# A change to a kernel

A Trainium2 kernel in raw Bass. Each change is traced through the code before it is run; then its result is given, and at the end why.

## The inputs

From the reference program:

~~~python
kernel_name = 'mk_flamingo_gated_d2_seqx_r8_370c61'
~~~

The reference program's inputs, by name, type and shape:

~~~text
x: float32 [64, 64, 128]
ctx_1024: float32 [64, 64, 128]
g_xattn: float32 [2]
g_ffn: float32 [2]
L0_xattn_wq_w: float32 [128, 128]
L0_xattn_wq_b: float32 [128]
L0_xattn_wk_w: float32 [128, 128]
L0_xattn_wk_b: float32 [128]
L0_xattn_wv_w: float32 [128, 128]
L0_xattn_wv_b: float32 [128]
L0_xattn_wo_w: float32 [128, 128]
L0_xattn_wo_b: float32 [128]
L0_ffn_Wg: float32 [128, 8]
L0_ffn_W1: float32 [8, 128, 256]
L0_ffn_W2: float32 [8, 128, 256]
L0_ffn_W3: float32 [8, 256, 128]
L1_xattn_w_sim: float32 [384]
L1_xattn_b_sim: float32 [1]
L1_xattn_W_qv: float32 [512, 128]
L1_xattn_b_qv: float32 [128]
L1_ffn_Wg: float32 [8, 128]
L1_ffn_bg: float32 [8]
L1_ffn_W1: float32 [8, 64, 128]
L1_ffn_W2: float32 [8, 128, 64]
~~~

## The kernel

This version passes the check below. Parts that the changes do not touch are left out, as marked.

~~~python
from contextlib import ExitStack
import numpy as np
import concourse.bass as bass
from concourse import mybir
F32 = mybir.dt.float32
BF16 = mybir.dt.bfloat16
U32 = mybir.dt.uint32
ACT = mybir.ActivationFunctionType
ALU = mybir.AluOpType
AX = mybir.AxisListType.X
P = 128
D = 128
L = 64
NH = 16
DH = D // NH
NG = 4
HG = NH // NG
E = 8
HID = 256
R = 64
SCALING = 2.0
TOKENS = 64 * L
EPS = 1e-5
REGION = TOKENS + P
NB = 2 * TOKENS // P + E
WRITTEN = {1: "a_x", 2: "c_sum", 3: "c_x"}
WRITES = {1: 1, 2: 2, 3: 1}
FAR = -1e30
CH = TOKENS // P
UA = CH // 2
# ... lines 31 to 34 left out
C_ID, C_KM, C_VM, C_IO, C_BI, C_UP, C_RG, C_TR, C_J = 0, 128, 132, 134, 142, 144, 272, 280, 344
C_N = C_J + NB
R_BO, R_BQV, R_BG, R_BS = 0, 128, 256, 264
R_N = 265
# ... lines 39 to 57 left out
def flamingo(nc, x, ctx_tok, ctx_t, wq, wk, wv, wo, cols, rows, gates, consts, far,
             f0_wg, f0_w12, f0_w3, wqv, f1_wg, f1_w1, f1_w2, out):
    with ExitStack() as stack:
        def sb(name, shape, dt=F32):
            return stack.enter_context(nc.sbuf_tensor(name, shape, dt))
        def sem(name):
            return stack.enter_context(nc.semaphore(name))
# ... lines 65 to 80 left out
        bqs = sb("bqs", [P, 1])
# ... lines 82 to 84 left out
        xn = sb("xn", [P, 2, 4, D])
        cT = sb("cT", [P, 2, 4 * P])
        ctk = sb("ctk", [P, 2, 4, D])
        xT = sb("xT", [P, 2, 4 * P])
        QT = sb("QT", [P, NG, 2 * P])
        Kb = sb("Kb", [P, HG, 2 * P])
        Vb = sb("Vb", [P, 2, 4, NH // 2, 18])
        Pr = sb("Pr", [P, 2, NG, 512])
        PT = sb("PT", [P, NG, 512])
        mx = sb("mx", [P, NG, 8])
        rec = sb("rec", [P, NH, 2])
        att = sb("att", [P, 2 * D])
        attT = sb("attT", [P, 2 * P])
        f0g_s = sb("f0g_s", [P, E])
# ... lines 99 to 107 left out
        xr = sb("xr", [P, 2, 2, D])
        upb = sb("upb", [P, P], BF16)
        onb = sb("onb", [P, P], BF16)
        chosen = sb("chosen", [P, 2, E], BF16)
        run = sb("run", [P, E])
        pos = sb("pos", [P, 2, E])
# ... lines 114 to 174 left out
        bank = [stack.enter_context(nc.psum_tensor(f"bank{i}", [P, 512], F32)) for i in range(8)]
        sent = nc.dram_tensor("sent", (E * REGION + E * P, D), F32, kind="Internal").ap()
        done = nc.dram_tensor("done", (NB * P, D), F32, kind="Internal").ap()
# ... lines 178 to 180 left out
        ld_cT = [sem(f"ld_cT{i}") for i in range(2)]
# ... lines 182 to 190 left out
        def S(name):
            if name not in names:
                names[name] = sem(name)
            return names[name]
        START_AT_ONE = {
# ... lines 196 to 199 left out
        }
        def start_at_one(eng, which):
            for name in START_AT_ONE[which]:
                eng.sem_inc(S(name), 1)
# ... lines 204 to 206 left out
        ctx_v = ctx_tok.rearrange("(t p) c -> p t c", p=P)
        def wait_alone(eng, semaphore, value):
            if not isinstance(value, int):
                eng.compute_val(value)
            eng.wait_ge(ld_small, 80)
            eng.wait_ge(semaphore, value)
        def skewed(eng, units, first, ahead, body):
            turns = (units - first - ahead) // 2
            with eng.Fori(0, turns) as i:
                for s in range(2):
                    body(i * 2 + (first + s), s, ahead)
            for u in range(first + 2 * turns, units):
                body(u, (u - first) % 2, units - 1 - u)
        def blocks(eng, step):
            for t in range(8):
                step(t, t % 4, t, 4)
            with eng.Fori(0, NB // 4 - 2) as i:
                for q in range(4):
                    step(i * 4 + (8 + q), q, 8, 4)
            for t in range(NB, NB + 3):
                step(t, t % 4, 8, NB - 1 - t)
        @block.sync
        def _(sp):
# ... lines 230 to 234 left out
            for i in range(4):
                sp.dma_start(xs[:, 8 * i:8 * i + 8, :], x_v[:, 8 * i:8 * i + 8, :]).then_inc(ld_x[i], 16)
                if i == 0:
                    for s in range(2):
                        sp.dma_start(cT[:, s, 0:2 * P], ctx_t[:, 2 * P * s:2 * P * (s + 1)]).then_inc(ld_cT[s], 16)
            with sp.Fori(0, UA // 2 - 1) as i:
                u = i * 2
                for s in range(2):
                    sp.wait_ge(S("a_qk"), u + (s + 1))
                    sp.dma_start(cT[:, s, 0:2 * P], ctx_t[:, bass.ds((u + (s + 2)) * (2 * P), 2 * P)]).then_inc(ld_cT[s], 16)
            sp.wait_ge(fill, 10)
            for e in range(E):
# ... lines 247 to 255 left out
            def b_load(t, k):
                r = sp.value_load(table[0:1, 1, bass.ds(t, 1)], min_val=0, max_val=E * REGION + (E - 1) * P)
                sp.dma_start(xb[:, k, :], sent[bass.ds(r, P), :]).then_inc(ld_b[k], 16)
            def b_store(t, k):
                sp.wait_ge(S("b_ys"), t + 1)
                sp.dma_start(done[bass.ds(t * P, P), :], yb[:, k, :]).then_inc(st_b[k], 16)
# ... lines 262 to 272 left out
                    b_store(i * 4 + (8 + k - 6), (k + 2) % 4)
            for t in range(NB - 6, NB):
                b_store(t, t % 4)
            sp.wait_ge(S("a_qk"), UA)
            for s in range(2):
                sp.dma_start(cT[:, s, :], ctx_t[:, 4 * P * s:4 * P * (s + 1)]).then_inc(ld_cC[s], 16)
                sp.dma_start(ctk[:, s], ctx_v[:, 4 * s:4 * s + 4, :]).then_inc(ld_cC[s], 16)
# ... lines 280 to 290 left out
        def _(pool):
            start_at_one(pool, "gpsimd")
            for c, value in enumerate((EPS, 1.0, -0.5, float(np.e))):
                nc.gpsimd.memset(half[:, c:c + 1], value).then_inc(fill, 1)
            nc.gpsimd.memset(ones[:], 1.0).then_inc(fill, 1)
            nc.gpsimd.memset(wv_eo[:], 0.0).then_inc(fill, 1)
            nc.gpsimd.memset(zero[:], 0.0).then_inc(fill, 1)
            nc.gpsimd.memset(onb[:], 1.0).then_inc(fill, 1)
            nc.gpsimd.memset(chosen[:], 0.0).then_inc(fill, 1)
            nc.gpsimd.memset(QT[:], 0.0).then_inc(fill, 1)
# ... lines 301 to 308 left out
            def rstd(k, u, n):
                pool.wait_ge(S(f"mv{k}"), 1 + u * n + n)
                h = k % 2
                nc.gpsimd.tensor_tensor(ve[:, h, 0:n], mv[:, h, 0:n, 1], half[:, 0:1].to_broadcast([P, n]), ALU.add).then_inc(S(f"ve{k // 3}"), 1)
                pool.wait_ge(S(f"ve{k // 3}"), stats_units[k] + u + 1)
                nc.gpsimd.tensor_copy(ln[:, bass.ds(u * n, n), 0], mv[:, h, 0:n, 0])
                nc.gpsimd.tensor_tensor(ln[:, bass.ds(u * n, n), 1], ve[:, h, 0:n], half[:, 2:3].to_broadcast([P, n]), ALU.pow).then_inc(S(f"ln{k}"), 1)
            def second_weight(k, u, n):
                pool.wait_ge(S("dif"), gated[k] + u + 1)
                nc.gpsimd.tensor_tensor(pe2[:, 0:n], half[:, 3:4].to_broadcast([P, n]), dif[:, 0:n], ALU.pow).then_inc(S("second"), 1)
            def send(u, s):
                wait_alone(pool, S("r_row"), u + 1)
                for k in range(2):
                    for c in range(2):
                        nc.gpsimd.indirect_dma_start(sent, bass.IndirectOffsetOnAxis(ap=rowu[:, s, 2 * k + c:2 * k + c + 1], axis=0),
                                                     xr[:, s, c, :], None).then_inc(sent_s[s], 16)
            def fetch(u, s):
                if not isinstance(u, int) or u >= 2:
                    wait_alone(pool, S("c_sum"), u * 2 - 1)
                nc.gpsimd.tensor_copy(gidx[:, s, :].rearrange("p (a j) -> p a j", a=2), back[:, bass.ds(u * 2, 2), :]).then_inc(S("c_idx"), 1)
                wait_alone(pool, S("c_idx"), u + 1)
                for j in range(8):
                    nc.gpsimd.indirect_dma_start(yg[:, s, j, :], None, done,
                                                 bass.IndirectOffsetOnAxis(ap=gidx[:, s, j:j + 1], axis=0)).then_inc(back_s[s], 16)
            with pool.Fori(0, U4) as u:
                rstd(0, u, 4)
            with pool.Fori(0, UA // 2) as i:
                for s in range(2):
                    rstd(1, i * 2 + s, 2)
                    second_weight(1, i * 2 + s, 2)
                    send(i * 2 + s, s)
            pool.wait_ge(S("back"), 1)
            for k in range(4):
                pool.wait_ge(st_b[k], 16 * (NB // 4))
            fetch(0, 0)
            fetch(1, 1)
# ... lines 345 to 359 left out
        def _(a):
# ... lines 361 to 364 left out
            nc.scalar.activation(tg[:], gate[:], ACT.Tanh).then_inc(prep_act, 1)
            nc.scalar.activation(bqs[:], colv[:, BQ:BQ + 1], ACT.Copy, scale=float(DH) ** -0.5).then_inc(prep_act, 1)
            def a_xts(u):
                a.wait_ge(S("a_xt"), u + 1)
                nc.scalar.activation(xT[:, 0, 0:2 * P], bank[4][:, 0:2 * P], ACT.Copy).then_inc(S("a_xts"), 1)
            def a_qks(u):
                a.wait_ge(S("a_qk"), u + 1)
                for g in range(NG):
                    rows_g = slice(32 * g, 32 * (g + 1))
                    nc.scalar.activation(QT[rows_g, g, :], bank[4][rows_g, 0:2 * P], ACT.Identity, bias=bqs[rows_g], scale=float(DH) ** -0.5)
                for j in range(HG):
                    last = nc.scalar.activation(Kb[:, j, :], bank[4][:, 2 * P:4 * P], ACT.Identity,
                                                bias=bkm[:, j:j + 1], scale=cst[:, C_KM + j:C_KM + j + 1])
                last.then_inc(S("a_qks"), 1)
            def a_exp(u, s, g):
                a.wait_ge(S("a_sub"), u * 4 + (g + 1))
                nc.scalar.activation(Pr[:, s, g, :], Pr[:, s, g, :], ACT.Exp).then_inc(S("a_exp"), 1)
            def a_pts(u, g):
                a.wait_ge(S("a_pt"), u * 4 + (g + 1))
                if g == 0:
                    a.wait_ge(S("a_pv"), 1 + u)
                nc.scalar.activation(PT[:, g, :], bank[6 + g % 2][:], ACT.Copy).then_inc(S("a_pts"), 1)
            def a_ats(u):
                a.wait_ge(S("a_at"), u + 1)
                nc.scalar.activation(attT[:], bank[4][:, 0:2 * P], ACT.Copy).then_inc(S("a_ats"), 1)
            a.wait_ge(prep, 3)
            a.wait_ge(fill, 10)
            a_xts(0)
            a_qks(0)
            for g in range(NG):
                a_exp(0, 0, g)
            def r_xts(v):
                a.wait_ge(S("r_xt"), v + 1)
                nc.scalar.activation(xT[:, 1, 0:2 * P], bank[6][:, 0:2 * P], ACT.Copy).then_inc(S("r_xts"), 1)
            def body_a(u, s, left):
                a_pts(u, 0)
                a_pts(u, 1)
                if left:
                    a_xts(u + 1)
                    a_qks(u + 1)
                a_pts(u, 2)
                a_pts(u, 3)
                if not isinstance(u, int) or u:
                    r_xts(u - 1)
                if left:
                    a_exp(u + 1, 1 - s, 0)
                    a_exp(u + 1, 1 - s, 1)
                a_ats(u)
                if left:
                    a_exp(u + 1, 1 - s, 2)
                    a_exp(u + 1, 1 - s, 3)
            body_a(0, 0, 2)
            body_a(1, 1, 2)
            skewed(a, UA, 2, 2, body_a)
            r_xts(UA - 1)
            def b_step(t, q, first, last):
                k = q % 2
                if last >= 0:
                    a.wait_ge(S("b_xt"), t + 1)
                    nc.scalar.activation(xbT[:, k, :], bank[k][:, 0:P], ACT.Copy).then_inc(S("b_xts"), 1)
                if first >= 1 and last >= -1:
                    a.wait_ge(S("b_hg"), t)
                    if first >= 3:
                        a.wait_ge(S("b_act"), t - 2)
                    nc.scalar.activation(sil[:, 1 - k, :], bank[3 - k][:, 0:HID], ACT.Silu).then_inc(S("b_sil"), 1)
                if first >= 2 and last >= -2:
                    a.wait_ge(S("b_at"), t - 1)
                    if first >= 4:
                        a.wait_ge(S("b_y"), t - 3)
                    nc.scalar.activation(aT[:, k], bank[4 + k][:, 0:2 * P].rearrange("p (j n) -> p j n", n=P), ACT.Copy).then_inc(S("b_ats"), 1)
            blocks(a, b_step)
            def c_xts(u, s):
                a.wait_ge(S("c_xt"), u + 1)
                nc.scalar.activation(xT[:, s, :], bank[0][:], ACT.Copy).then_inc(S("c_xts"), 1)
            def c_exp(u, s):
                a.wait_ge(S("c_nmx"), u + 1)
# ... lines 441 to 444 left out
            def c_bexp(u):
                a.wait_ge(S("c_bsub"), u + 1)
                nc.scalar.activation(brow[:], brow[:], ACT.Exp).then_inc(S("c_bexp"), 1)
            def c_pts(u):
                a.wait_ge(S("c_pt"), u + 1)
                nc.scalar.activation(PcT[:], bank[3][:], ACT.Copy).then_inc(S("c_pts"), 1)
            def c_hqs(u):
                a.wait_ge(S("c_hq"), u + 1)
                nc.scalar.activation(hqT[:], bank[4][:], ACT.Copy).then_inc(S("c_hqs"), 1)
# ... lines 454 to 465 left out
            def d_xts(u, s):
                a.wait_ge(S("d_xt"), u + 1)
                nc.scalar.activation(xT[:, s, :], bank[0][:], ACT.Copy).then_inc(S("d_xts"), 1)
# ... lines 469 to 490 left out
        def _(v):
# ... lines 492 to 502 left out
            nc.vector.tensor_copy(run[:], cst[:, C_RG:C_RG + E]).then_inc(S("r_run"), 1)
# ... lines 504 to 515 left out
            def stats(k, u, n):
                wait_alone(v, S(f"mv{k}"), 1 + u * n)
                if k:
                    wait_alone(v, S(WRITTEN[k]), 1 + (u + 1) * WRITES[k])
                for c in range(n):
                    nc.vector.bn_stats(stat[:, k % 2, c, :], xs[:, u * n + c, :]).then_inc(S(f"bn{k // 3}"), 1)
                wait_alone(v, S(f"ln{k}"), 1 + u)
                wait_alone(v, S(f"bn{k // 3}"), CH * (k % 3) + u * n + n)
                for c in range(n):
                    nc.vector.bn_aggr(mv[:, k % 2, c, :], stat[:, k % 2, c, :]).then_inc(S(f"mv{k}"), 1)
            def norm(u, n, dst, signal, k=0):
                if k:
                    v.wait_ge(S(f"ln{k}"), 2 + u)
                for c in range(n):
                    last = nc.vector.tensor_scalar(dst[:, c, :], xs[:, u * n + c, :], ln[:, u * n + c, 0:1],
                                                   ln[:, u * n + c, 1:2], ALU.subtract, ALU.mult)
                last.then_inc(S(signal), 1)
# ... lines 533 to 536 left out
            v.wait_ge(S("ln0"), 1 + U4)
            def a_vs(u, s):
                v.wait_ge(S("a_v"), u + 1)
                nc.vector.tensor_copy(Vb[:, s, :, :, 0:16],
                                      bank[5][:].rearrange("p (b h d) -> p b h d", b=4, d=16)).then_inc(S("a_vs"), 1)
            def a_sub(u, s, g):
                v.wait_ge(S("a_s"), u * 4 + (g + 1))
                sc = bank[g][:].rearrange("p (m k) -> p m k", k=L)
                nc.vector.tensor_reduce(mx[:, g, :], sc, AX, ALU.max).then_inc(S("a_max"), 1)
                v.wait_ge(S("a_max"), u * 4 + (g + 1))
                nc.vector.tensor_tensor(Pr[:, s, g, :].rearrange("p (m k) -> p m k", k=L), sc,
                                        mx[:, g, :].unsqueeze(2).to_broadcast([P, 8, L]), ALU.subtract).then_inc(S("a_sub"), 1)
            def a_nrm(u):
                v.wait_ge(S("a_pv"), 1 + u + 1)
                o = bank[5][:, 0:NH * 18].rearrange("p (m c) -> p m c", c=18)
                nc.vector.reciprocal(rec[:], o[:, :, 16:18]).then_inc(S("a_rec"), 1)
                v.wait_ge(S("a_rec"), u + 1)
                nc.vector.tensor_tensor(att[:].rearrange("p (m e d) -> p m e d", e=2, d=DH),
                                        o[:, :, 0:16].rearrange("p m (e d) -> p m e d", e=2),
                                        rec[:].unsqueeze(3).to_broadcast([P, NH, 2, DH]), ALU.mult).then_inc(S("a_nrm"), 1)
            def a_x(u):
                v.wait_ge(S("a_y"), u + 1)
                xu = xs[:, bass.ds(u * 2, 2), :] if not isinstance(u, int) else xs[:, 2 * u:2 * u + 2, :]
                nc.vector.tensor_tensor(xu, bank[4][:, 2 * P:4 * P].rearrange("p (c d) -> p c d", d=D), xu, ALU.add).then_inc(S("a_x"), 1)
                stats(1, u, 2)
            norm(0, 2, xn[:, 0], "a_ln")
            norm(1, 2, xn[:, 1], "a_ln")
            a_vs(0, 0)
            for g in range(NG):
                a_sub(0, 0, g)
            def choose(k, u, n, scores):
                one, all_n = gated[k] + u, gated[k] * 2 + u * n
                v.wait_ge(S("lgp"), one + 1)
                nc.vector.tensor_copy(lg[:, 0:n, :], scores).then_inc(S("lgs"), 1)
                wait_alone(v, S("lgs"), one + 1)
                for c in range(n):
                    nc.vector.max(top[:, c, :], lg[:, c, :]).then_inc(S("top"), 1)
                v.wait_ge(S("top"), all_n + n)
                nc.vector.tensor_tensor(dif[:, 0:n], top[:, 0:n, 1], top[:, 0:n, 0], ALU.subtract).then_inc(S("dif"), 1)
                for c in range(n):
                    nc.vector.max_index(idx[:, c, :], top[:, c, :], lg[:, c, :]).then_inc(S("idx"), 1)
                v.wait_ge(S("idx"), all_n + n)
                nc.vector.tensor_copy(idf[:, 0:n, :], idx[:, 0:n, :]).then_inc(S("idf"), 1)
                v.wait_ge(S("idf"), one + 1)
                for h in range(2):
                    nc.vector.tensor_tensor(oh[:, h, 0:n, :], iota.unsqueeze(1).to_broadcast([P, n, E]),
                                            idf[:, 0:n, h:h + 1].to_broadcast([P, n, E]), ALU.is_equal).then_inc(S("oh"), 1)
            def weigh(k, u, n, g, factor, w1, w2):
                one, two = gated[k] + u, gated[k] * 2 + u * 2
                v.wait_ge(S("second"), one + 1)
                nc.vector.tensor_scalar(den[:, 0:n], pe2[:, 0:n], 1.0, None, ALU.add).then_inc(S("den"), 1)
                v.wait_ge(S("den"), two + 1)
                nc.vector.reciprocal(den[:, 0:n], den[:, 0:n]).then_inc(S("den"), 1)
                v.wait_ge(S("den"), two + 2)
                nc.vector.tensor_scalar(w1, den[:, 0:n], tg[:, g:g + 1], factor, ALU.mult, ALU.mult).then_inc(S("w"), 1)
                v.wait_ge(S("w"), two + 1)
                nc.vector.tensor_tensor(w2, w1, pe2[:, 0:n], ALU.mult).then_inc(S("w"), 1)
            def r_ln(w, s):
                if not isinstance(w, int) or w >= 2:
                    v.wait_ge(sent_s[s], (w - s) * 32)
                norm(w, 2, xr[:, s], "r_ln", 1)
            def r_choose(w):
                choose(1, w, 2, bank[6][:, 2 * P:2 * P + 2 * E].rearrange("p (c e) -> p c e", e=E))
                v.wait_ge(S("oh"), w * 2 + 2)
                nc.vector.tensor_tensor(chosen[:], oh[:, 0, 0:2, :], oh[:, 1, 0:2, :], ALU.add).then_inc(S("r_m"), 1)
            def r_rows(w, s):
                v.wait_ge(S("r_rank"), w + 1)
                v.wait_ge(S("r_run"), w + 1)
                nc.vector.tensor_tensor(pos[:], bank[7][:, 0:2 * E].rearrange("p (c e) -> p c e", e=E),
                                        run[:].unsqueeze(1).to_broadcast([P, 2, E]), ALU.add).then_inc(S("r_pos"), 1)
                v.wait_ge(S("r_pos"), w + 1)
                nc.vector.tensor_tensor(run[:], bank[7][:, 2 * E:3 * E], run[:], ALU.add).then_inc(S("r_run"), 1)
                nc.vector.tensor_tensor(ohp[:], oh[:, :, 0:2, :], pos[:].unsqueeze(1).to_broadcast([P, 2, 2, E]), ALU.mult).then_inc(S("r_ohp"), 1)
                v.wait_ge(S("r_ohp"), w + 1)
                nc.vector.tensor_reduce(row[:], ohp[:].rearrange("p k c e -> p (k c) e"), AX, ALU.add).then_inc(S("r_red"), 1)
                v.wait_ge(S("r_red"), w + 1)
                nc.vector.tensor_copy(rowu[:, s, :], row[:]).then_inc(S("r_row"), 1)
                nc.vector.tensor_copy(kept_row[:, bass.ds(w, 1), :], row[:].unsqueeze(1)).then_inc(S("r_kept"), 1)
                nc.vector.tensor_copy(kept_e[:, bass.ds(w, 1), :].rearrange("p a (k c) -> p a k c", k=2),
                                      idf[:, 0:2, 0:2].rearrange("p c k -> p k c").unsqueeze(1)).then_inc(S("r_kept"), 1)
                weigh(1, w, 2, 2, 1.0, kept_w[:, bass.ds(w, 1), 0:2].rearrange("p a c -> p (a c)"),
                      kept_w[:, bass.ds(w, 1), 2:4].rearrange("p a c -> p (a c)"))
            def body_a(u, s, left):
                routed = not isinstance(u, int) or u
                if left:
                    a_vs(u + 1, 1 - s)
                if left >= 2:
                    norm(u + 2, 2, xn[:, s], "a_ln")
                if routed:
                    r_ln(u - 1, 1 - s)
                if left:
                    a_sub(u + 1, 1 - s, 0)
                    a_sub(u + 1, 1 - s, 1)
                a_nrm(u)
                if left:
                    a_sub(u + 1, 1 - s, 2)
                if routed:
                    r_choose(u - 1)
                if left:
                    a_sub(u + 1, 1 - s, 3)
                a_x(u)
                if routed:
                    r_rows(u - 1, 1 - s)
            body_a(0, 0, 2)
            body_a(1, 1, 2)
            skewed(v, UA, 2, 2, body_a)
            r_ln(UA - 1, 1)
            r_choose(UA - 1)
            r_rows(UA - 1, 1)
            n_table = [0]
            def then(ins):
                n_table[0] += 1
                ins.then_inc(S("steps"), 1)
                v.wait_ge(S("steps"), n_table[0])
            v.wait_ge(S("r_run"), UA + 1)
            nc.vector.tensor_copy(tail[:], run[0:1, :]).then_inc(S("tail"), 1)
            then(nc.vector.tensor_tensor(cntf[:], run[:], cst[:, C_RG:C_RG + E], ALU.subtract))
            then(nc.vector.tensor_scalar(cnt[:], cntf[:], float(P - 1), None, ALU.add))
# ... lines 655 to 678 left out
            def b_step(t, q, first, last):
                k = q % 2
                if first >= 1 and last >= -1:
                    v.wait_ge(S("b_sil"), t)
                    if first >= 3:
                        v.wait_ge(S("b_at"), t - 2)
                    nc.vector.tensor_tensor(act[:, 1 - k, :], sil[:, 1 - k, :], bank[3 - k][:, HID:2 * HID], ALU.mult).then_inc(S("b_act"), 1)
                if first >= 3:
                    v.wait_ge(S("b_y"), t - 2)
                    slot = (q + 1) % 4
                    if first >= 7:
                        v.wait_ge(st_b[slot], (t - (3 + slot)) * 4)
                    nc.vector.tensor_copy(yb[:, slot, :], bank[7 - k][:, 0:D]).then_inc(S("b_ys"), 1)
# ... lines 692 to 744 left out
            def c_ehq(u, s):
                v.wait_ge(S("c_hqs"), u + 1)
                nc.vector.tensor_tensor(ehq[:], hqT[:], xT[:, s, :], ALU.mult).then_inc(S("c_ehq"), 1)
# ... lines 748 to 793 left out
            def d_choose(u):
                choose(3, u, 4, bank[7][:, 0:4 * E].rearrange("p (c e) -> p c e", e=E))
# ... lines 796 to 822 left out
        def _(pe):
# ... lines 824 to 826 left out
            mm(bank[7][0:1, 0:D], colv[:, BV:BV + 1], wo_s[:], start=True, stop=False)
            mm(bank[7][0:1, 0:D], ones[0:1, 0:1], rowv[0:1, R_BO:R_BO + D], start=False, stop=True).then_inc(prep_pe, 1)
            def transposes(done, dst, src, n):
                for c in range(n):
                    last = nc.tensor.transpose(dst[:, P * c:P * (c + 1)], src(c), ident)
                last.then_inc(S(done), 1)
            def a_xt(u, s):
                pe.wait_ge(S("a_ln"), u + 1)
                transposes("a_xt", bank[4], lambda c: xn[:, s, c, :], 2)
            def a_v(u, s, arrived):
                pe.wait_ge(ld_cT[s], arrived)
                for b in range(4):
                    for e in range(2):
                        last = mm(bank[5][L * e:L * (e + 1), P * b:P * (b + 1)], cT[:, s, L * b:L * (b + 1)],
                                  wv_eo[:, e, :], start=True, stop=True)
                last.then_inc(S("a_v"), 1)
            def a_qk(u, s):
                pe.wait_ge(S("a_xts"), u + 1)
                mm(bank[4][:, 0:2 * P], wq_s[:], xT[:, 0, 0:2 * P], start=True, stop=True)
                mm(bank[4][:, 2 * P:4 * P], wk_s[:], cT[:, s, 0:2 * P], start=True, stop=True).then_inc(S("a_qk"), 1)
            def a_s(u, g):
                for p in range(2):
                    for b in range(2):
                        t = P * p + L * b
                        last = mm(bank[g][L * b:L * (b + 1), 256 * p:256 * (p + 1)], QT[:, g, t:t + L],
                                  Kb[:, :, t:t + L], start=True, stop=True)
                last.then_inc(S("a_s"), 1)
            def a_s2(u, g):
                pe.wait_ge(S("a_sub"), u * 4 + (g - 3))
                a_s(u, g)
            def a_pt(u, s, g):
                pe.wait_ge(S("a_exp"), u * 4 + (g + 1))
                pe.wait_ge(S("a_pts"), 1 + u * 4 + max(g - 1, 0))
                transposes("a_pt", bank[6 + g % 2], lambda c: Pr[:, s, g, P * c:P * (c + 1)], 4)
            def a_pv(u, s, g):
                pe.wait_ge(S("a_pts"), 1 + u * 4 + (g + 1))
                for p in range(2):
                    for h in range(2):
                        for b in range(2):
                            m = (p * 8 + 2 * g + h) * 18
                            c = P * (2 * p + h) + L * b
                            last = mm(bank[5][L * b:L * (b + 1), m:m + 18], PT[:, g, c:c + L],
                                      Vb[:, s, 2 * p + b, 2 * g + h, :], start=True, stop=True)
                if g == NG - 1:
                    last.then_inc(S("a_pv"), 1)
            def a_at(u):
                pe.wait_ge(S("a_nrm"), 1 + u + 1)
                transposes("a_at", bank[4], lambda c: att[:, D * c:D * (c + 1)], 2)
            def a_y(u):
                pe.wait_ge(S("a_ats"), u + 1)
                for c in range(2):
                    o = bank[4][:, P * (2 + c):P * (3 + c)]
                    mm(o, attT[:, P * c:P * (c + 1)], wo_s[:], start=True, stop=False)
                    last = mm(o, ones[:], row0[:], start=False, stop=True)
                last.then_inc(S("a_y"), 1)
            a_xt(0, 0)
            a_v(0, 0, 16)
            a_qk(0, 0)
            pe.wait_ge(S("a_qks"), 1)
            for g in range(NG):
                a_s(0, g)
            pe.wait_ge(prep_b0, 1)
            def r_x(w, s, freed):
                pe.wait_ge(S("r_ln"), w + 1)
                pe.wait_ge(S("a_pts"), freed)
                transposes("r_xt", bank[6], lambda c: xr[:, s, c, :], 2)
            def r_lg(w):
                pe.wait_ge(S("r_xts"), w + 1)
                for c in range(2):
                    last = mm(bank[6][:, 2 * P + E * c:2 * P + E * (c + 1)], xT[:, 1, P * c:P * (c + 1)], f0g_s[:], start=True, stop=True)
                last.then_inc(S("lgp"), 1)
            def r_rank(w, freed):
                pe.wait_ge(S("r_m"), w + 1)
                pe.wait_ge(S("a_pts"), freed)
                mm(bank[7][:, 0:E], upb[:], chosen[:, 0, :], start=True, stop=True)
                mm(bank[7][:, E:2 * E], onb[:], chosen[:, 0, :], start=True, stop=False)
                mm(bank[7][:, E:2 * E], upb[:], chosen[:, 1, :], start=False, stop=True)
                mm(bank[7][:, 2 * E:3 * E], onb[:], chosen[:, 0, :], start=True, stop=False)
                mm(bank[7][:, 2 * E:3 * E], onb[:], chosen[:, 1, :], start=False, stop=True).then_inc(S("r_rank"), 1)
            pe.wait_ge(S("r_prep"), 1)
            pe.wait_ge(ld_f0g, 16)
            def body_a(u, s, left):
                routed = not isinstance(u, int) or u
                if not isinstance(u, int) or u >= 2:
                    pe.wait_ge(S("lgs"), u - 1)
                a_pt(u, s, 0)
                if not isinstance(u, int) or u >= 2:
                    pe.wait_ge(S("r_run"), u)
                a_pt(u, s, 1)
                if left:
                    pe.wait_ge(S("a_x"), 1 + u)
                    pe.wait_ge(S("a_qks"), u + 1)
                    a_xt(u + 1, 1 - s)
                    pe.wait_ge(S("a_nrm"), 1 + u)
                    pe.wait_ge(S("a_vs"), u + 1)
                    a_v(u + 1, 1 - s, (u - s) * 8 + (16 if s == 0 else 32))
                    a_qk(u + 1, 1 - s)
                a_pt(u, s, 2)
                a_pt(u, s, 3)
                if left:
                    pe.wait_ge(S("a_vs"), u + 2)
                a_pv(u, s, 0)
                a_pv(u, s, 1)
                if left:
                    pe.wait_ge(S("a_qks"), u + 2)
                    a_s2(u + 1, 0)
                a_pv(u, s, 2)
                if routed:
                    r_x(u - 1, 1 - s, 1 + u * 4 + 3)
                if left:
                    a_s2(u + 1, 1)
                if routed:
                    r_lg(u - 1)
                a_pv(u, s, 3)
                if left:
                    a_s2(u + 1, 2)
                a_at(u)
                if left:
                    a_s2(u + 1, 3)
                if routed:
                    r_rank(u - 1, 1 + u * 4 + 4)
                a_y(u)
            body_a(0, 0, 2)
            body_a(1, 1, 2)
            skewed(pe, UA, 2, 2, body_a)
            pe.wait_ge(S("lgs"), UA - 1)
            pe.wait_ge(S("r_run"), UA)
            r_x(UA - 1, 1, 1 + UA * 4)
            r_lg(UA - 1)
            r_rank(UA - 1, 1 + UA * 4)
            pe.wait_ge(S("table"), 2)
            pe.wait_ge(ld_f0, 32)
            def expert(t):
                return pe.value_load(table[0:1, 0, bass.ds(t, 1)], min_val=0, max_val=E - 1)
            def b_step(t, q, first, last):
                k = q % 2
                if last >= 0:
                    pe.wait_ge(ld_b[q], (t - q) * 4 + 16)
                    if first >= 2:
                        pe.wait_ge(S("b_xts"), t - 1)
                    transposes("b_xt", bank[k], lambda c: xb[:, q, :], 1)
                if first >= 1 and last >= -1:
                    e = expert(t - 1)
                    pe.wait_ge(S("b_xts"), t)
                    if first >= 3:
                        pe.wait_ge(S("b_act"), t - 2)
                    mm(bank[3 - k][:], xbT[:, 1 - k, :], f0w12_s[:, bass.ds(e, 1), :].rearrange("p e n -> p (e n)"),
                       start=True, stop=True).then_inc(S("b_hg"), 1)
                if first >= 2 and last >= -2:
                    pe.wait_ge(S("b_act"), t - 1)
                    if first >= 4:
                        pe.wait_ge(S("b_ats"), t - 3)
                    transposes("b_at", bank[4 + k], lambda c: act[:, k, P * c:P * (c + 1)], 2)
                if first >= 3:
                    e = expert(t - 3)
                    pe.wait_ge(S("b_ats"), t - 2)
                    if first >= 5:
                        pe.wait_ge(S("b_ys"), t - 4)
                    for j in range(2):
                        last_mm = mm(bank[7 - k][:, 0:D], aT[:, 1 - k, j, :],
                                     f0w3_s[:, bass.ds(e, 1), j, :].rearrange("p e n -> p (e n)"), start=j == 0, stop=j == 1)
                    last_mm.then_inc(S("b_y"), 1)
# ... lines 989 to 991 left out
            def c_xt(u, s):
                pe.wait_ge(S("c_ln"), u + 1)
                transposes("c_xt", bank[0], lambda c: xn[:, s, c, :], 4)
# ... lines 995 to 1005 left out
            def c_mt(u):
                pe.wait_ge(S("c_mcol"), u + 1)
                nc.tensor.transpose(bank[2][0:4, P:2 * P], mcol[:], ident).then_inc(S("c_mt"), 1)
# ... lines 1009 to 1106 left out
def kernel(**inputs):
# ... lines 1108 to 1135 left out
    args = {n: nc.dram_tensor(n + "_dram", v.shape, mybir.dt.from_np(v.dtype), kind="ExternalInput").ap()
            for n, v in arrays.items()}
    args["out"] = nc.dram_tensor("out_dram", (TOKENS, D), F32, kind="ExternalOutput").ap()
# ... lines 1139 to 1142 left out
~~~

## The check

Each version is built for the chip and then run in the instruction-level simulator with its race detector on. The run must end, and the outputs must be finite and agree with the reference within bounds. A version can fail by a data race, a semaphore race, a deadlock, NaN or inf, wrong values, a read of memory that it has not written, or a refusal by the build. The simulator fills memory that was never written with NaN and refuses most reads of bytes that still belong to an earlier tile.

## Change 1, to the kernel above

~~~diff
--- before.py
+++ after.py
@@ -22,6 +22,7 @@
 TOKENS = 64 * L
 EPS = 1e-5
 REGION = TOKENS + P
+RK = 2 * P + 2 * E
 NB = 2 * TOKENS // P + E
 WRITTEN = {1: "a_x", 2: "c_sum", 3: "c_x"}
 WRITES = {1: 1, 2: 2, 3: 1}
@@ -86,8 +87,8 @@
         cT = sb("cT", [P, 2, 4 * P])
         ctk = sb("ctk", [P, 2, 4, D])
         xT = sb("xT", [P, 2, 4 * P])
-        QT = sb("QT", [P, NG, 2 * P])
-        Kb = sb("Kb", [P, HG, 2 * P])
+        QT = sb("QT", [P, 2, NG, 2 * P])
+        Kb = sb("Kb", [P, 2, HG, 2 * P])
         Vb = sb("Vb", [P, 2, 4, NH // 2, 18])
         Pr = sb("Pr", [P, 2, NG, 512])
         PT = sb("PT", [P, NG, 512])
@@ -217,6 +218,20 @@
                     body(i * 2 + (first + s), s, ahead)
             for u in range(first + 2 * turns, units):
                 body(u, (u - first) % 2, units - 1 - u)
+        def has(u):
+            return not isinstance(u, int) or 0 <= u < UA
+        def attention(eng, it):
+            for u in range(-3, 2):
+                it(u, u % 2)
+            turns = (UA - 5) // 2
+            with eng.Fori(0, turns) as i:
+                for s in range(2):
+                    it(i * 2 + (2 + s), s)
+            for u in range(2 + 2 * turns, UA + 2):
+                it(u, u % 2)
+        def wait(eng, semaphore, value):
+            if not isinstance(value, int) or value > 0:
+                eng.wait_ge(semaphore, value)
         def blocks(eng, step):
             for t in range(8):
                 step(t, t % 4, t, 4)
@@ -240,7 +255,7 @@
             with sp.Fori(0, UA // 2 - 1) as i:
                 u = i * 2
                 for s in range(2):
-                    sp.wait_ge(S("a_qk"), u + (s + 1))
+                    sp.wait_ge(S("a_v"), u + (s + 1))
                     sp.dma_start(cT[:, s, 0:2 * P], ctx_t[:, bass.ds((u + (s + 2)) * (2 * P), 2 * P)]).then_inc(ld_cT[s], 16)
             sp.wait_ge(fill, 10)
             for e in range(E):
@@ -273,7 +288,7 @@
                     b_store(i * 4 + (8 + k - 6), (k + 2) % 4)
             for t in range(NB - 6, NB):
                 b_store(t, t % 4)
-            sp.wait_ge(S("a_qk"), UA)
+            sp.wait_ge(S("a_v"), UA)
             for s in range(2):
                 sp.dma_start(cT[:, s, :], ctx_t[:, 4 * P * s:4 * P * (s + 1)]).then_inc(ld_cC[s], 16)
                 sp.dma_start(ctk[:, s], ctx_v[:, 4 * s:4 * s + 4, :]).then_inc(ld_cC[s], 16)
@@ -332,11 +347,13 @@
                                                  bass.IndirectOffsetOnAxis(ap=gidx[:, s, j:j + 1], axis=0)).then_inc(back_s[s], 16)
             with pool.Fori(0, U4) as u:
                 rstd(0, u, 4)
-            with pool.Fori(0, UA // 2) as i:
-                for s in range(2):
-                    rstd(1, i * 2 + s, 2)
-                    second_weight(1, i * 2 + s, 2)
-                    send(i * 2 + s, s)
+            rstd(1, 0, 2)
+            def body_a(u, s, left):
+                if left:
+                    rstd(1, u + 1, 2)
+                second_weight(1, u, 2)
+                send(u, s)
+            skewed(pool, UA, 0, 2, body_a)
             pool.wait_ge(S("back"), 1)
             for k in range(4):
                 pool.wait_ge(st_b[k], 16 * (NB // 4))
@@ -367,13 +384,13 @@
             def a_xts(u):
                 a.wait_ge(S("a_xt"), u + 1)
                 nc.scalar.activation(xT[:, 0, 0:2 * P], bank[4][:, 0:2 * P], ACT.Copy).then_inc(S("a_xts"), 1)
-            def a_qks(u):
+            def a_qks(u, s):
                 a.wait_ge(S("a_qk"), u + 1)
                 for g in range(NG):
                     rows_g = slice(32 * g, 32 * (g + 1))
-                    nc.scalar.activation(QT[rows_g, g, :], bank[4][rows_g, 0:2 * P], ACT.Identity, bias=bqs[rows_g], scale=float(DH) ** -0.5)
+                    nc.scalar.activation(QT[rows_g, s, g, :], bank[4][rows_g, 0:2 * P], ACT.Identity, bias=bqs[rows_g], scale=float(DH) ** -0.5)
                 for j in range(HG):
-                    last = nc.scalar.activation(Kb[:, j, :], bank[4][:, 2 * P:4 * P], ACT.Identity,
+                    last = nc.scalar.activation(Kb[:, s, j, :], bank[4][:, 2 * P:4 * P], ACT.Identity,
                                                 bias=bkm[:, j:j + 1], scale=cst[:, C_KM + j:C_KM + j + 1])
                 last.then_inc(S("a_qks"), 1)
             def a_exp(u, s, g):
@@ -389,34 +406,31 @@
                 nc.scalar.activation(attT[:], bank[4][:, 0:2 * P], ACT.Copy).then_inc(S("a_ats"), 1)
             a.wait_ge(prep, 3)
             a.wait_ge(fill, 10)
-            a_xts(0)
-            a_qks(0)
-            for g in range(NG):
-                a_exp(0, 0, g)
             def r_xts(v):
                 a.wait_ge(S("r_xt"), v + 1)
                 nc.scalar.activation(xT[:, 1, 0:2 * P], bank[6][:, 0:2 * P], ACT.Copy).then_inc(S("r_xts"), 1)
-            def body_a(u, s, left):
-                a_pts(u, 0)
-                a_pts(u, 1)
-                if left:
-                    a_xts(u + 1)
-                    a_qks(u + 1)
-                a_pts(u, 2)
-                a_pts(u, 3)
-                if not isinstance(u, int) or u:
-                    r_xts(u - 1)
-                if left:
+            def it_a(u, s):
+                if has(u):
+                    a_pts(u, 0)
+                    a_pts(u, 1)
+                if has(u - 1):
+                    a_ats(u - 1)
+                if has(u + 2):
+                    a_xts(u + 2)
+                if has(u - 2):
+                    r_xts(u - 2)
+                if has(u):
+                    a_pts(u, 2)
+                    a_pts(u, 3)
+                if has(u + 1):
                     a_exp(u + 1, 1 - s, 0)
                     a_exp(u + 1, 1 - s, 1)
-                a_ats(u)
-                if left:
+                if has(u + 2):
+                    a_qks(u + 2, s)
+                if has(u + 1):
                     a_exp(u + 1, 1 - s, 2)
                     a_exp(u + 1, 1 - s, 3)
-            body_a(0, 0, 2)
-            body_a(1, 1, 2)
-            skewed(a, UA, 2, 2, body_a)
-            r_xts(UA - 1)
+            attention(a, it_a)
             def b_step(t, q, first, last):
                 k = q % 2
                 if last >= 0:
@@ -541,7 +555,7 @@
                                       bank[5][:].rearrange("p (b h d) -> p b h d", b=4, d=16)).then_inc(S("a_vs"), 1)
             def a_sub(u, s, g):
                 v.wait_ge(S("a_s"), u * 4 + (g + 1))
-                sc = bank[g][:].rearrange("p (m k) -> p m k", k=L)
+                sc = bank[g % 2][:].rearrange("p (m k) -> p m k", k=L)
                 nc.vector.tensor_reduce(mx[:, g, :], sc, AX, ALU.max).then_inc(S("a_max"), 1)
                 v.wait_ge(S("a_max"), u * 4 + (g + 1))
                 nc.vector.tensor_tensor(Pr[:, s, g, :].rearrange("p (m k) -> p m k", k=L), sc,
@@ -557,13 +571,8 @@
             def a_x(u):
                 v.wait_ge(S("a_y"), u + 1)
                 xu = xs[:, bass.ds(u * 2, 2), :] if not isinstance(u, int) else xs[:, 2 * u:2 * u + 2, :]
-                nc.vector.tensor_tensor(xu, bank[4][:, 2 * P:4 * P].rearrange("p (c d) -> p c d", d=D), xu, ALU.add).then_inc(S("a_x"), 1)
+                nc.vector.tensor_tensor(xu, bank[2][:, 2 * P:4 * P].rearrange("p (c d) -> p c d", d=D), xu, ALU.add).then_inc(S("a_x"), 1)
                 stats(1, u, 2)
-            norm(0, 2, xn[:, 0], "a_ln")
-            norm(1, 2, xn[:, 1], "a_ln")
-            a_vs(0, 0)
-            for g in range(NG):
-                a_sub(0, 0, g)
             def choose(k, u, n, scores):
                 one, all_n = gated[k] + u, gated[k] * 2 + u * n
                 v.wait_ge(S("lgp"), one + 1)
@@ -596,16 +605,16 @@
                     v.wait_ge(sent_s[s], (w - s) * 32)
                 norm(w, 2, xr[:, s], "r_ln", 1)
             def r_choose(w):
-                choose(1, w, 2, bank[6][:, 2 * P:2 * P + 2 * E].rearrange("p (c e) -> p c e", e=E))
+                choose(1, w, 2, bank[3][:, 2 * P:2 * P + 2 * E].rearrange("p (c e) -> p c e", e=E))
                 v.wait_ge(S("oh"), w * 2 + 2)
                 nc.vector.tensor_tensor(chosen[:], oh[:, 0, 0:2, :], oh[:, 1, 0:2, :], ALU.add).then_inc(S("r_m"), 1)
             def r_rows(w, s):
                 v.wait_ge(S("r_rank"), w + 1)
                 v.wait_ge(S("r_run"), w + 1)
-                nc.vector.tensor_tensor(pos[:], bank[7][:, 0:2 * E].rearrange("p (c e) -> p c e", e=E),
+                nc.vector.tensor_tensor(pos[:], bank[3][:, RK:RK + 2 * E].rearrange("p (c e) -> p c e", e=E),
                                         run[:].unsqueeze(1).to_broadcast([P, 2, E]), ALU.add).then_inc(S("r_pos"), 1)
                 v.wait_ge(S("r_pos"), w + 1)
-                nc.vector.tensor_tensor(run[:], bank[7][:, 2 * E:3 * E], run[:], ALU.add).then_inc(S("r_run"), 1)
+                nc.vector.tensor_tensor(run[:], bank[3][:, RK + 2 * E:RK + 3 * E], run[:], ALU.add).then_inc(S("r_run"), 1)
                 nc.vector.tensor_tensor(ohp[:], oh[:, :, 0:2, :], pos[:].unsqueeze(1).to_broadcast([P, 2, 2, E]), ALU.mult).then_inc(S("r_ohp"), 1)
                 v.wait_ge(S("r_ohp"), w + 1)
                 nc.vector.tensor_reduce(row[:], ohp[:].rearrange("p k c e -> p (k c) e"), AX, ALU.add).then_inc(S("r_red"), 1)
@@ -616,33 +625,29 @@
                                       idf[:, 0:2, 0:2].rearrange("p c k -> p k c").unsqueeze(1)).then_inc(S("r_kept"), 1)
                 weigh(1, w, 2, 2, 1.0, kept_w[:, bass.ds(w, 1), 0:2].rearrange("p a c -> p (a c)"),
                       kept_w[:, bass.ds(w, 1), 2:4].rearrange("p a c -> p (a c)"))
-            def body_a(u, s, left):
-                routed = not isinstance(u, int) or u
-                if left:
-                    a_vs(u + 1, 1 - s)
-                if left >= 2:
-                    norm(u + 2, 2, xn[:, s], "a_ln")
-                if routed:
-                    r_ln(u - 1, 1 - s)
-                if left:
+            def it_a(u, s):
+                if has(u - 1):
+                    a_nrm(u - 1)
+                if has(u + 3):
+                    wait(v, S("a_xt"), u + 2)
+                    norm(u + 3, 2, xn[:, 1 - s], "a_ln")
+                if has(u - 2):
+                    r_ln(u - 2, s)
+                if has(u):
+                    a_vs(u, s)
+                if has(u + 1):
                     a_sub(u + 1, 1 - s, 0)
                     a_sub(u + 1, 1 - s, 1)
-                a_nrm(u)
-                if left:
+                if has(u - 1):
+                    a_x(u - 1)
+                if has(u - 2):
+                    r_choose(u - 2)
+                if has(u + 1):
                     a_sub(u + 1, 1 - s, 2)
-                if routed:
-                    r_choose(u - 1)
-                if left:
                     a_sub(u + 1, 1 - s, 3)
-                a_x(u)
-                if routed:
-                    r_rows(u - 1, 1 - s)
-            body_a(0, 0, 2)
-            body_a(1, 1, 2)
-            skewed(v, UA, 2, 2, body_a)
-            r_ln(UA - 1, 1)
-            r_choose(UA - 1)
-            r_rows(UA - 1, 1)
+                if has(u - 2):
+                    r_rows(u - 2, s)
+            attention(v, it_a)
             n_table = [0]
             def then(ins):
                 n_table[0] += 1
@@ -832,9 +837,10 @@
                 last.then_inc(S(done), 1)
             def a_xt(u, s):
                 pe.wait_ge(S("a_ln"), u + 1)
+                wait(pe, S("a_qks"), u)
                 transposes("a_xt", bank[4], lambda c: xn[:, s, c, :], 2)
-            def a_v(u, s, arrived):
-                pe.wait_ge(ld_cT[s], arrived)
+            def a_v(u, s):
+                pe.wait_ge(S("a_nrm"), 1 + u)
                 for b in range(4):
                     for e in range(2):
                         last = mm(bank[5][L * e:L * (e + 1), P * b:P * (b + 1)], cT[:, s, L * b:L * (b + 1)],
@@ -842,24 +848,27 @@
                 last.then_inc(S("a_v"), 1)
             def a_qk(u, s):
                 pe.wait_ge(S("a_xts"), u + 1)
+                pe.wait_ge(ld_cT[s], (u - s) * 8 + 16)
                 mm(bank[4][:, 0:2 * P], wq_s[:], xT[:, 0, 0:2 * P], start=True, stop=True)
                 mm(bank[4][:, 2 * P:4 * P], wk_s[:], cT[:, s, 0:2 * P], start=True, stop=True).then_inc(S("a_qk"), 1)
-            def a_s(u, g):
+            def a_s(u, s, g):
+                if g == 0:
+                    pe.wait_ge(S("a_qks"), u + 1)
+                wait(pe, S("a_sub"), u * 4 + (g - 1))
                 for p in range(2):
                     for b in range(2):
                         t = P * p + L * b
-                        last = mm(bank[g][L * b:L * (b + 1), 256 * p:256 * (p + 1)], QT[:, g, t:t + L],
-                                  Kb[:, :, t:t + L], start=True, stop=True)
+                        last = mm(bank[g % 2][L * b:L * (b + 1), 256 * p:256 * (p + 1)], QT[:, s, g, t:t + L],
+                                  Kb[:, s, :, t:t + L], start=True, stop=True)
                 last.then_inc(S("a_s"), 1)
-            def a_s2(u, g):
-                pe.wait_ge(S("a_sub"), u * 4 + (g - 3))
-                a_s(u, g)
             def a_pt(u, s, g):
                 pe.wait_ge(S("a_exp"), u * 4 + (g + 1))
-                pe.wait_ge(S("a_pts"), 1 + u * 4 + max(g - 1, 0))
+                wait(pe, S("a_pts"), u * 4 + g)
                 transposes("a_pt", bank[6 + g % 2], lambda c: Pr[:, s, g, P * c:P * (c + 1)], 4)
             def a_pv(u, s, g):
                 pe.wait_ge(S("a_pts"), 1 + u * 4 + (g + 1))
+                if g == 0:
+                    pe.wait_ge(S("a_vs"), u + 1)
                 for p in range(2):
                     for h in range(2):
                         for b in range(2):
@@ -871,89 +880,73 @@
                     last.then_inc(S("a_pv"), 1)
             def a_at(u):
                 pe.wait_ge(S("a_nrm"), 1 + u + 1)
-                transposes("a_at", bank[4], lambda c: att[:, D * c:D * (c + 1)], 2)
+                pe.wait_ge(S("a_x"), 1 + u)
+                transposes("a_at", bank[2], lambda c: att[:, D * c:D * (c + 1)], 2)
             def a_y(u):
                 pe.wait_ge(S("a_ats"), u + 1)
                 for c in range(2):
-                    o = bank[4][:, P * (2 + c):P * (3 + c)]
+                    o = bank[2][:, P * (2 + c):P * (3 + c)]
                     mm(o, attT[:, P * c:P * (c + 1)], wo_s[:], start=True, stop=False)
                     last = mm(o, ones[:], row0[:], start=False, stop=True)
                 last.then_inc(S("a_y"), 1)
-            a_xt(0, 0)
-            a_v(0, 0, 16)
-            a_qk(0, 0)
-            pe.wait_ge(S("a_qks"), 1)
-            for g in range(NG):
-                a_s(0, g)
             pe.wait_ge(prep_b0, 1)
-            def r_x(w, s, freed):
+            def r_x(w, s):
                 pe.wait_ge(S("r_ln"), w + 1)
-                pe.wait_ge(S("a_pts"), freed)
-                transposes("r_xt", bank[6], lambda c: xr[:, s, c, :], 2)
+                pe.wait_ge(S("r_run"), w + 1)
+                transposes("r_xt", bank[3], lambda c: xr[:, s, c, :], 2)
             def r_lg(w):
                 pe.wait_ge(S("r_xts"), w + 1)
                 for c in range(2):
-                    last = mm(bank[6][:, 2 * P + E * c:2 * P + E * (c + 1)], xT[:, 1, P * c:P * (c + 1)], f0g_s[:], start=True, stop=True)
+                    last = mm(bank[3][:, 2 * P + E * c:2 * P + E * (c + 1)], xT[:, 1, P * c:P * (c + 1)], f0g_s[:], start=True, stop=True)
                 last.then_inc(S("lgp"), 1)
-            def r_rank(w, freed):
+            def r_rank(w):
                 pe.wait_ge(S("r_m"), w + 1)
-                pe.wait_ge(S("a_pts"), freed)
-                mm(bank[7][:, 0:E], upb[:], chosen[:, 0, :], start=True, stop=True)
-                mm(bank[7][:, E:2 * E], onb[:], chosen[:, 0, :], start=True, stop=False)
-                mm(bank[7][:, E:2 * E], upb[:], chosen[:, 1, :], start=False, stop=True)
-                mm(bank[7][:, 2 * E:3 * E], onb[:], chosen[:, 0, :], start=True, stop=False)
-                mm(bank[7][:, 2 * E:3 * E], onb[:], chosen[:, 1, :], start=False, stop=True).then_inc(S("r_rank"), 1)
+                of = [bank[3][:, RK + E * c:RK + E * (c + 1)] for c in range(3)]
+                mm(of[0], upb[:], chosen[:, 0, :], start=True, stop=True)
+                mm(of[1], onb[:], chosen[:, 0, :], start=True, stop=False)
+                mm(of[1], upb[:], chosen[:, 1, :], start=False, stop=True)
+                mm(of[2], onb[:], chosen[:, 0, :], start=True, stop=False)
+                mm(of[2], onb[:], chosen[:, 1, :], start=False, stop=True).then_inc(S("r_rank"), 1)
             pe.wait_ge(S("r_prep"), 1)
             pe.wait_ge(ld_f0g, 16)
-            def body_a(u, s, left):
-                routed = not isinstance(u, int) or u
-                if not isinstance(u, int) or u >= 2:
-                    pe.wait_ge(S("lgs"), u - 1)
-                a_pt(u, s, 0)
-                if not isinstance(u, int) or u >= 2:
-                    pe.wait_ge(S("r_run"), u)
-                a_pt(u, s, 1)
-                if left:
-                    pe.wait_ge(S("a_x"), 1 + u)
-                    pe.wait_ge(S("a_qks"), u + 1)
-                    a_xt(u + 1, 1 - s)
-                    pe.wait_ge(S("a_nrm"), 1 + u)
-                    pe.wait_ge(S("a_vs"), u + 1)
-                    a_v(u + 1, 1 - s, (u - s) * 8 + (16 if s == 0 else 32))
-                    a_qk(u + 1, 1 - s)
-                a_pt(u, s, 2)
-                a_pt(u, s, 3)
-                if left:
-                    pe.wait_ge(S("a_vs"), u + 2)
-                a_pv(u, s, 0)
-                a_pv(u, s, 1)
-                if left:
-                    pe.wait_ge(S("a_qks"), u + 2)
-                    a_s2(u + 1, 0)
-                a_pv(u, s, 2)
-                if routed:
-                    r_x(u - 1, 1 - s, 1 + u * 4 + 3)
-                if left:
-                    a_s2(u + 1, 1)
-                if routed:
-                    r_lg(u - 1)
-                a_pv(u, s, 3)
-                if left:
-                    a_s2(u + 1, 2)
-                a_at(u)
-                if left:
-                    a_s2(u + 1, 3)
-                if routed:
-                    r_rank(u - 1, 1 + u * 4 + 4)
-                a_y(u)
-            body_a(0, 0, 2)
-            body_a(1, 1, 2)
-            skewed(pe, UA, 2, 2, body_a)
-            pe.wait_ge(S("lgs"), UA - 1)
-            pe.wait_ge(S("r_run"), UA)
-            r_x(UA - 1, 1, 1 + UA * 4)
-            r_lg(UA - 1)
-            r_rank(UA - 1, 1 + UA * 4)
+            def it_a(u, s):
+                if has(u):
+                    a_pt(u, s, 0)
+                    a_pt(u, s, 1)
+                    a_v(u, s)
+                if has(u + 1):
+                    a_s(u + 1, 1 - s, 0)
+                if has(u - 1):
+                    a_at(u - 1)
+                if has(u + 2):
+                    a_xt(u + 2, s)
+                if has(u + 1):
+                    a_s(u + 1, 1 - s, 1)
+                if has(u - 2):
+                    r_x(u - 2, s)
+                if has(u):
+                    a_pt(u, s, 2)
+                    a_pt(u, s, 3)
+                if has(u - 1):
+                    a_y(u - 1)
+                if has(u - 2):
+                    r_lg(u - 2)
+                if has(u):
+                    a_pv(u, s, 0)
+                    a_pv(u, s, 1)
+                if has(u + 2):
+                    a_qk(u + 2, s)
+                if has(u + 1):
+                    a_s(u + 1, 1 - s, 2)
+                if has(u):
+                    a_pv(u, s, 2)
+                if has(u - 2):
+                    r_rank(u - 2)
+                if has(u + 1):
+                    a_s(u + 1, 1 - s, 3)
+                if has(u):
+                    a_pv(u, s, 3)
+            attention(pe, it_a)
             pe.wait_ge(S("table"), 2)
             pe.wait_ge(ld_f0, 32)
             def expert(t):
~~~

### Trace

1. Hunks, in order.
   - `RK = 2*P + 2*E` (272) is added as a column offset.
   - `QT` and `Kb` gain a leading slot dimension of 2, which is 4 KiB per partition each.
   - New helpers `has`, `attention` and `wait`.
   - SP's refill of `cT` and the later `ld_cC` loads wait on `a_v` instead of `a_qk`.
   - Pool runs `rstd(1, u+1)` ahead of `second_weight(u)` and `send(u)`.
   - ACT: `a_qks(u, s)` writes slot s, and the new `it_a` replaces `body_a`.
   - V: `a_sub` reads `bank[g % 2]`, `a_x` reads bank 2, `r_choose` and `r_rows` read bank 3, and there is a new `it_a`.
   - PE: scores go to banks 0/1, `a_at`/`a_y` to bank 2, `r_x`/`r_lg`/`r_rank` to bank 3. Bank 4 keeps `a_xt`/`a_qk`, bank 5 `a_v`/`a_pv`, banks 6/7 `a_pt`. Waits are rewritten.

2. Loop bounds. `CH` = 32 and `UA` = 16. `attention` calls u = -3..1, then turns = 5 gives u = 2..11, then u = 12..17. In the loop the largest look-ahead is 11+3 = 14 < 16 and the smallest look-back is 0, so a symbolic u answering True in `has` is right. Slot s equals u % 2 everywhere: u=-3 gives s=1, so `norm(0)` goes to `xn[:, 0]`, and `a_xt(0, 0)` at u=-2 reads that slot.

3. `cT`. Is it overwritten while still needed, or read before it arrives? `a_qk(u)` waits `ld_cT[s] >= (u-s)*8+16`, 16 for u=0 and 1, 32 for u=2 and 3. `a_v(u)` comes two iterations later on the same queue, so it needs no wait of its own. SP reloads slot s after `a_v >= u+s+1`. The Trainium skill's TensorE page says matmuls start and complete in program order, so `a_qk` of that unit has read too. PE's `a_qk(u+2)` follows `a_v(u)` in iteration u, so the refill can arrive in time. Closed.

4. `QT`/`Kb` slots. `a_qks(u+2, s)` overwrites what `a_s(u, s, *)` read. It waits `a_qk >= u+3`, issued in PE iteration u, while those `a_s` were in iteration u-1. The zero rows come from `memset(QT[:])`, which covers both slots, and ACT waits `fill, 10`. The growth is 8 KiB; the total cannot be formed from the printed lines.

5. Scores, banks 0/1. `a_s(u,g)` waits `a_sub >= 4u+g-1`, which is the completion of index 4u+g-2, the earlier user of the same bank. For u=1, g=0 that is 3: `a_sub(0,2)` is done, on bank 0. `a_sub` increments after the subtract, and the subtract itself waits on the reduce. Correct.

6. Bank 4. `a_xt(u)` waits `a_qks >= u`, so the unit u-1 read is over; `a_qk(u)` waits `a_xts >= u+1`. Bank 5: `a_v(u)` waits `a_nrm >= 1+u`, and `a_pv(u,0)` waits `a_vs >= u+1`. Bank 2: `a_at(u)` waits `a_x >= 1+u`, and `a_y` waits `a_ats`. With the start-at-one bias (`1 +` in the printed waits for `a_nrm`, `a_x` and `a_pts`) each count covers the previous reader.

7. Banks 6/7 for `a_pt`. The wait is `a_pts >= 4u+g` with the bias of one, so 4u+g-1 copies are complete, up to index 4u+g-2. That frees the bank from the previous `a_pt`. Does anything else touch banks 6/7 in this phase? The old waits `lgs >= u-1` before `a_pt(u,0)` and `r_run >= u` before `a_pt(u,1)` protected the routing data there and were removed, so routing must have left those banks completely.

8. Routing, each line in turn. `r_x`: `transposes("r_xt", bank[3], ...)`. `r_lg`: `bank[3][:, 2*P+...]`. `r_choose`: bank 3. `r_rank` and `r_rows`: bank 3 at `RK`. On ACT, `r_xts` appears in the diff as an unchanged line: `nc.scalar.activation(xT[:, 1, 0:2 * P], bank[6][:, 0:2 * P], ACT.Copy)`. It still reads bank 6, while its producer now writes bank 3.

9. Is that stale read at least ordered with bank 6's writer? Take u=2.
   - PE: `a_pt(2,0)` to bank 6, `a_pt(2,1)` to bank 7, and others, then `r_x(0, 0)`, which increments `r_xt` to 1, then `a_pt(2,2)` to bank 6.
   - ACT: `a_pts(2,0)`, `a_pts(2,1)`, `a_ats(1)`, `a_xts(4)`, then `r_xts(0)`, waiting `r_xt >= 1`, then `a_pts(2,2)`.
   - `a_pt(2,2)` waits `a_exp >= 11`, which ACT raised in its iteration 1, and `a_pts >= 10`, which is 9 copies plus the bias and is met by `a_pts(2,0)`, ahead of `r_xts(0)` on ACT.

   Neither wait refers to `r_xts`. PE may begin `a_pt(2,2)` as soon as `r_x(0)` is issued, and the completion of `r_x(0)` is what releases the ACT read. A PE write and an ACT read of the same bytes of bank 6 have no edge between them. The first PE instruction after that which waits on `r_xts` is `r_lg(0)`, later than `a_pt(2,2)`. The skill's PSUM page calls such an access a bank collision.

10. Does this recur? In the middle trip u=7, `a_pt(7,2)` waits `a_exp >= 31` and `a_pts >= 30`, and `r_xts(5)` is again unordered with it. At u=16 and 17 no `a_pt` remains, so the read is only of stale scores. Even on a lucky schedule, `xT[:, 1]` holds transposed probabilities in place of the normalised tokens, and the router logits are wrong.

11. Might a deadlock come before u=2? `pe.wait_ge(prep_b0, 1)`, `r_prep` and `ld_f0g` now precede the first `a_xt`. Their producers are partly in left-out lines, but the old V, ACT and SP loop bodies, fully printed, do not contain them, so they precede those loops or sit on other queues. Within iteration u, V's `a_nrm(u-1)` needs only PE iteration u-1; `a_x(u-1)` needs `a_y(u-1)`, fed by `a_ats(u-1)`; `r_choose(u-2)` comes after the `stats(u-1)` that Pool's `rstd(1, u-1)` wants before `second_weight(u-2)`. No cycle is seen.

12. Bank 3 itself: `r_x(w)` waits `r_run >= w+1`, so `r_rows(w-1)` has read; `r_rank` follows `r_m`, raised after the logits were copied. `sent_s >= (w-s)*32` matches four 16-count sends per unit, 64 for w=2. Nothing further.

13. Weighing. The only fault found is the `r_xts` source left at bank 6. It gives an unordered PE write against an ACT read from u=2 on, and wrong gate logits behind that. The race is met during attention, well before any output can be compared, and no wait in the printed code removes it. The forecast is a failure by data race.

Verdict before the run: it fails with a data race (chance of passing: 2 in 100).

### Result

The version failed with a data race.

~~~text
PsumBankConflict: PSUM bank conflict (core 0): Activation READ(bank4) and the earlier PE WRITE(bank4) both use PSUM bank 4, partitions 0-31, and nothing orders them: the earlier instruction is PE instruction #126 and engine Activation is only synchronized with PE instructions through #124.
Prior Instruction I-4498 :  PE Matmult out=[dt.float32@bank4_set+128:[[512, 128], [1, 128]]] in=[dt.float32@cst_set:[[416, 128], [1, 128]], dt.float32@xn_set+640:[[1024, 128], [1, 128]]] start_tensor_calc=True stop_tensor_calc=True is_transpose=True tile_size=(128, 128) tile_position=(0, 0)  update:S[a_xt]++1
Current Instruction I-1177 : ACT Activation wait:S[a_at]>=1 out=[dt.float32@attT_set:[[256, 128], [1, 256]]] in=[dt.float32@bank4_set:[[512, 128], [1, 256]], 0, 1, 0] func=ActivationFunctionType.Copy  update:S[a_ats]++1
~~~

## Trying a fix

The message names ACT's `a_ats` copy, waiting `a_at >= 1`, as the reader of bank 4, and the second transpose of `a_xt`, PE #126, as the earlier writer. Its input `xn_set+640` is slot 1, chunk 1: in iteration u=1 PE issues `a_at(0)` and then `a_xt(3)`. The `a_at` wait orders ACT only through #124. The change moved `a_at` to bank 2 but left `bank[4]` in `a_ats`, so ACT reads x transposes instead of attention. Step 6 missed this. Step 8 found the same slip in `r_xts`, left on bank 6 while `r_x` writes bank 3. Each copy has to read its producer's bank; an added wait would order wrong data, and moving the producers back would undo the bank split. Both sources are mended.

~~~diff
--- before.py
+++ after.py
@@ -404,10 +404,10 @@
             def a_ats(u):
                 a.wait_ge(S("a_at"), u + 1)
-                nc.scalar.activation(attT[:], bank[4][:, 0:2 * P], ACT.Copy).then_inc(S("a_ats"), 1)
+                nc.scalar.activation(attT[:], bank[2][:, 0:2 * P], ACT.Copy).then_inc(S("a_ats"), 1)
             a.wait_ge(prep, 3)
             a.wait_ge(fill, 10)
             def r_xts(v):
                 a.wait_ge(S("r_xt"), v + 1)
-                nc.scalar.activation(xT[:, 1, 0:2 * P], bank[6][:, 0:2 * P], ACT.Copy).then_inc(S("r_xts"), 1)
+                nc.scalar.activation(xT[:, 1, 0:2 * P], bank[3][:, 0:2 * P], ACT.Copy).then_inc(S("r_xts"), 1)
             def it_a(u, s):
                 if has(u):
~~~

`a_at` waits `a_x` and `a_y` waits `a_ats`, so the bank 2 copy lies between the right accesses. `r_x` waits `r_run` and `r_lg` waits `r_xts`, which brackets the bank 3 copy, also against V's reads. No count or space changes. The remaining risk is a fault hidden behind the early stop, in the new order of the queues or in setup lines left out; the printed waits show no cycle, so a pass is likely. Chance of passing: 88 in 100.

The patched version passed the check.

The pass confirms both reads in the simulator, not on a chip; no run tested the `r_xts` hunk alone. The patch cures the fault at its source, adds no wait and gives up no part of the change. "so ACT reads x transposes" is too narrow: `a_qk(2)` fills the same columns of bank 4 first, so until `a_xt(3)` writes, the copy would take unit 2's query projection.

## Why change 1 failed

The message's rule decides: same bank and quadrant, no order. The Trainium skill's PSUM page agrees that a TensorE write colliding with a ScalarE read is an error and mostly returns wrong data. Before the change, `pe.wait_ge(S("a_x"), 1 + u)` stood before `a_xt(u + 1, ...)`, and `a_x` follows `a_y`, which waits `a_ats`. A chip is harmed too: even without a collision `attT` gets bank 4's contents.

The trace in hindsight. The forecast of a data race was right, but by another pair: steps 8 and 9 decided it on `r_xts`, the same kind of leftover, first met at u=2; the message names `a_ats` at u=1. `r_xts` is a second fault in the code, whose race no run showed.

Step 6 is false for bank 4: "each count covers the previous reader" leaves out `a_ats`, which still reads bank 4 and which neither `a_ln` nor `a_qks`, the waits of `a_xt`, covers. For bank 2 the step takes `a_ats` for a reader, which it became only in the patched version. Step 13's "The only fault found" inherits this. Step 10's "stale scores" should be transposed probabilities, since scores go to banks 0/1.

Step 11 placed the producers of `prep_b0` and `r_prep` from left-out lines; the patched version's pass settles its deadlock doubt in the simulator.

To carry over. When a change moves a PSUM result to another bank, list every writer and reader of the old and new bank on all engines, including unchanged context lines. Then check that waits moved or dropped still order each remaining reader with the bank's next writer.
